# A change to a kernel

A Trainium2 kernel in raw Bass. Each change is traced through the code before it is run; then its result is given, and at the end why.

## The inputs

From the reference program:

~~~python
kernel_name = 'mk_decoder_preln_d1_seqx_r8_7f2920'
~~~

The reference program's inputs, by name, type and shape:

~~~text
x: float32 [2, 512, 128]
ctx_1024: float32 [2, 77, 128]
mask_BxS_ff1: float32 [2, 512]
mask_BxS2_ik0: int32 [2, 77]
L0_attn_Wq: float32 [128, 128]
L0_attn_Wk: float32 [128, 128]
L0_attn_Wv: float32 [128, 128]
L0_attn_Wo: float32 [128, 128]
L0_attn_bo: float32 [128]
L0_attn_gamma: float32 [128]
L0_attn_beta: float32 [128]
L0_xattn_Ws: float32 [128, 128]
L0_xattn_W: float32 [128, 128]
L0_xattn_w: float32 [128, 1]
L0_xattn_b: float32 [1, 128]
L0_xattn_Wcw: float32 [1, 128]
L0_xattn_bcw: float32 [1]
L0_xattn_Wcb: float32 [1, 128]
L0_xattn_bcb: float32 [1]
L0_ffn_gate_w: float32 [128, 8]
L0_ffn_gate_b: float32 [8]
L0_ffn_w1: float32 [8, 128, 256]
L0_ffn_b1: float32 [8, 256]
L0_ffn_w2: float32 [8, 128, 256]
L0_ffn_b2: float32 [8, 256]
L0_ffn_wg: float32 [8, 256, 256]
L0_ffn_bg: float32 [8, 256]
L0_ffn_w3: float32 [8, 256, 128]
L0_ffn_b3: float32 [8, 128]
~~~

## The kernel

This version passes the check below. Parts that the changes do not touch are left out, as marked.

~~~python
from contextlib import ExitStack
import concourse.bass as bass
from concourse import mybir
ALU = mybir.AluOpType
ACT = mybir.ActivationFunctionType
F32 = mybir.dt.float32
F32R = mybir.dt.float32r
I32 = mybir.dt.int32
U32 = mybir.dt.uint32
BF16 = mybir.dt.bfloat16
X = mybir.AxisListType.X
P = 128
# ... lines 13 to 20 left out
SUMS = (4, 3)
LAST = 3
def decoder_layer_program(nc, x, ctx, q_mask, Wq, Wk, Wv, Wo, bo, gamma, beta, Ws, W, w, xb, Wcw, bcw,
                          Wcb, bcb, gate_w, gate_b, w1, b1, w2, b2, wg, bg, w3, b3, out):
    B, L, D = x.shape
    T = ctx.shape[1]
    E, _, FF = w1.shape
    C = L // P
    FC = FF // P
    GROUPS = -(-T // GROUP)
    FIRST = T - (GROUPS - 1) * GROUP
    Q4 = 4
    QT = -(-T // Q4)
    QW = P // Q4
    TP = Q4 * QT
    assert D == P and L == C * P and 0 < FIRST <= GROUP and T % Q4 == 1 and QT <= QW
# ... lines 37 to 41 left out
    XB, WX, WCW, WCB = range(3 * E * FC, 3 * E * FC + 4)
    NROWS = 3 * E * FC + 4
# ... lines 44 to 51 left out
    with ExitStack() as stack:
# ... lines 53 to 56 left out
        bank = [stack.enter_context(nc.psum_tensor(f"bank{i}", [P, 512], F32)) for i in range(8)]
# ... lines 58 to 70 left out
        x_sb, h0, h0bo, xbeta, qE, kE, res, nrm, h0T, qET, kET = carved(
            [(B * C, D), (B, C, D)] + 6 * [(C, D)] + 3 * [(L,)])
        hs, ys, z = carved([(B, NT, ROW), (NT, D), (2, FC, P)])
        ctx_sb = sb("ctx_sb", [T, B, D])
        mask_i = sb("mask_i", [P, B, T], I32)
        wqkvo = sb("wqkvo", [P, 4, D])
        xw = sb("xw", [P, 2, D])
# ... lines 78 to 85 left out
        expert_i = sb("expert_i", [P, E], I32)
        expert_id = sb("expert_id", [P, E])
        minus_half = sb("minus_half", [P, C])
        before_f = sb("before_f", [P, P])
        before = sb("before", [P, P], BF16)
# ... lines 91 to 96 left out
        row_i = sb("row_i", [E, 1], I32)
        row_f = sb("row_f", [E, 1])
        home = sb("home", [P, E])
        over_home = sb("over_home", [P, E])
        pad_row = sb("pad_row", [P, ROW])
        cols = sb("cols", [P, NROWS])
        ctxT = sb("ctxT", [P, B * T])
        WvT = sb("WvT", [P, P])
        WvWo = sb("WvWo", [P, P])
        txtT = sb("txtT", [P, B * T])
        txtT_xb = sb("txtT_xb", [P, T])
        cwcb = sb("cwcb", [P, 2, B, Q4, QT])
        mask_f = sb("mask_f", [P, B, Q4, QT])
        w_pad = sb("w_pad", [P, 2 * QW - 1])
        stats = sb("stats", [P, C, 6])
# ... lines 112 to 126 left out
        h1 = sb("h1", [P, B, C, D])
        h1T = sb("h1T", [P, B, L])
        FT = sb("FT", [P, B, L])
# ... lines 130 to 132 left out
        rho = sb("rho", [P, C, Q4, QT])
# ... lines 134 to 188 left out
        mask_in, attn_w_in, ctx_in, rows_in, ln_rows_in, xw_in, small_in, gate_in = (
            sem(n) for n in ("mask_in", "attn_w_in", "ctx_in", "rows_in", "ln_rows_in", "xw_in", "small_in",
# ... lines 191 to 198 left out
        sum_in = [sem(f"sum_in{i}") for i in range(SUMS[B - 1])]
        over_w_in = [[sem(f"over_w_in{b}_{k}") for k in range(OVER)] for b in range(B)]
        out_stored = sem("out_stored")
        zeroed, ident_ready, consts_ready, rstd_ready, pool_rows = (
            sem(n) for n in ("zeroed", "ident_ready", "consts_ready", "rstd_ready", "pool_rows"))
# ... lines 204 to 207 left out
        v = {n: sem("v_" + n) for n in (
            "cols", "WvT", "WvWo", "txt", "h0", "neg_kmax", "neg_qmax", "AT", "C", "h1", "added",
            "centred", "mask", "rhoT", "exp_in", "wsbs_pre", "x2", "h2", "h2T", "dtop", "probs", "used", "slot", "owner",
            "over_cols", "z", "hT", "we", "weT", "start", "match", "rows", "att", "first")}
        copied = {n: sem("copied_" + n) for n in ("h0T", "kE", "qET", "h1T", "FT")}
        a = {n: sem("a_" + n) for n in (
            "kexp", "qexp", "tanh", "att", "wsbs", "etop", "x2b", "s", "y")}
        t = {n: sem("t_" + n) for n in (
            "cols", "WvWo", "txt", "h0T", "q", "k", "kE", "qET", "AT", "C", "out", "h1T", "FT", "rhoT",
            "rho", "h2T", "gate", "rank", "hT", "up", "g", "y", "over_cols", "weT", "b3", "sum")}
        block = stack.enter_context(nc.Block())
        def text_group(g):
            b, k = divmod(g, GROUPS)
            return b, FIRST + (k - 1) * GROUP if k else 0, GROUP if k else FIRST, g % RING
        def rows_by_act(g):
            if g in (GROUPS + 10, GROUPS + 11):
                return BY_ACT + 1
            return 0 if g in (GROUPS - 4, GROUPS - 3, 2 * GROUPS - 3, 2 * GROUPS - 2) else BY_ACT
        def from_psum(g):
            return GROUPS + 11 <= g < GROUPS + 16
# ... lines 228 to 239 stand in the diff
        end_dve = {(N0 + 7, 0): [0], (N0 + 7, 2): ["max"], (N0 + 8, 2): [2, "sums"], (N0 + 9, 0): [4, "stats"],
                   (N0 + 10, 0): [5], (N0 + 10, 1): [6, 7, "used"], (N0 + 11, 0): [9, 8, "slots"],
                   (N0 + 16, 0): ["we"], (N0 + 16, 1): ["owner"], (N0 + 18, 0): [10], (N0 + 19, 0): [11]}
        def positive(value):
            return not (isinstance(value, int) and value <= 0)
        attention_banks = [bank[0:4], bank[4:7] + [bank[3]]]
        end_bank = [bank[6], bank[7]]
        x1_bank, x2_bank = bank[0:2], bank[2:4]
        hT_bank, y_bank, g_bank = bank[4], bank[5], bank[6]
        sum_bank = [end_bank[B - 1], x1_bank[0], x2_bank[0]]
        SPLIT = 3
        chain_pe = [{0: [0], 5: [6], 6: [9], 8: [11]}, {5: [7]}, {8: [12]}]
        chain_act = [{1: [1], 6: [7]}, {}, {2: [3]}]
        chain_dve = [{2: ["sums"], 3: [4], 5: [5], 6: [7, "used"], 8: ["over_cols", 11], 9: [12]},
                     {0: ["max"], 1: [2], 3: ["stats"], 5: [6], 6: [8, 9, "slots"], 7: ["we", "owner"]}]
# ... lines 255 to 258 left out
        def _(sp):
# ... lines 260 to 263 left out
            sp.dma_start(rows[XB:XB + 1, :], xb).then_inc(rows_in, 16)
# ... lines 265 to 267 left out
            for i, m in enumerate((b1, b2, bg)):
# ... lines 269 to 272 left out
            for i, m in enumerate((bo, gamma, beta)):
                sp.dma_start(ln_rows[:, i, :], m.rearrange("(o d) -> o d", o=1).broadcast_to([P, D]))\
                    .then_inc(ln_rows_in, 16)
            for i, m in enumerate((Ws, W)):
                sp.dma_start(xw[:, i, :], m).then_inc(xw_in, 16)
            for i, m in enumerate((b1, b2, bg)):
# ... lines 279 to 297 left out
            def load_slots(b):
                sp.wait_ge(scattered[b], 16 * TOPK * C)
                for i, tiles in enumerate((slice(0, SPLIT), slice(SPLIT, NT))):
# ... lines 301 to 313 left out
            def load_sums(b):
                sp.wait_ge(start_stored[b], 16)
                for i in sums_in_turn(b):
                    sp.wait_ge(combined[b][i], 16 * len(range(i, SUMMED[b], SUMS[b])))
                    sp.dma_start(sum_rows(b, i), total[b][i][0:L].rearrange("(c p) d -> p c d", p=P))\
                        .then_inc(sum_in[i] if b + 1 == B else sums_in, 16)
            def store_rows(b):
# ... lines 321 to 324 left out
                else:
                    sp.dma_start(rows_out[:, 0:HALF], start_rows[:, b, 0:HALF]).then_inc(out_stored, 16)
# ... lines 327 to 342 left out
        def _(pool):
            nc.gpsimd.memset(ident[:], 0.0).then_inc(zeroed, 1)
            nc.gpsimd.memset(minus_half[:], -0.5).then_inc(consts_ready, 1)
            nc.gpsimd.iota(expert_i[:], pattern=[[1, E]], base=0, channel_multiplier=0)\
                .then_inc(consts_ready, 1)
# ... lines 348 to 350 left out
            pool.wait_ge(consts_ready, 2)
            def rstd_of(var=var_eps, to=rstd):
                nonlocal ln
                pool.wait_ge(var_ready, ln + 1)
                nc.gpsimd.tensor_tensor(to[:], var[:], minus_half[:], ALU.pow)\
                    .then_inc(rstd_ready, 1)
                ln += 1
            def attention_rows(b):
                pool.wait_ge(ln_rows_in, 16 * 3)
                pool.wait_ge(v["h0"], C * (b + 1))
                nc.gpsimd.tensor_tensor(h0bo_of[b], h0[:, b],
                                        ln_rows[:, 0:1, :].broadcast_to([P, C, D]), ALU.add)\
                    .then_inc(pool_rows, 1)
                nc.gpsimd.tensor_tensor(xbeta_of[b], x_sb[:, b * C:(b + 1) * C, :],
                                        ln_rows[:, 2:3, :].broadcast_to([P, C, D]), ALU.add)\
                    .then_inc(pool_rows, 1)
            def route_constants():
                nc.gpsimd.memset(before_f[:], 1.0).then_inc(zeroed, 1)
                nc.gpsimd.memset(lower[:], 1.0).then_inc(zeroed, 1)
                nc.gpsimd.memset(pad_row[:], 0.0).then_inc(zeroed, 1)
                nc.gpsimd.memset(ones_b[:], 1.0).then_inc(route_ready, 1)
                nc.gpsimd.memset(used[:], 0.0).then_inc(route_ready, 1)
                nc.gpsimd.iota(full_i[:], pattern=[[P, FULL]], base=0, channel_multiplier=0)\
                    .then_inc(route_ready, 1)
                nc.gpsimd.iota(row_i[:], pattern=[[0, 1]], base=0, channel_multiplier=1)\
                    .then_inc(route_ready, 1)
                nc.gpsimd.iota(tile_i[:], pattern=[[1, OVER]], base=0, channel_multiplier=0)\
                    .then_inc(route_ready, 1)
                for b in range(B):
                    for k in range(TOPK):
                        nc.gpsimd.iota(hrow[:, b, k, :, TOK].bitcast(I32), pattern=[[P, C]], base=0,
                                       channel_multiplier=1).then_inc(route_ready, 1)
                pool.wait_ge(zeroed, 4)
                nc.gpsimd.affine_select(out=before_f[:], in_=before_f[:], compare_op=ALU.is_ge, fill=0.0,
                                        base=-1, pattern=[[1, P]], channel_multiplier=-1)\
                    .then_inc(route_ready, 1)
                nc.gpsimd.affine_select(out=lower[:], in_=lower[:], compare_op=ALU.is_ge, fill=0.0,
                                        base=-1, pattern=[[1, E], [-1, E]], channel_multiplier=0)\
                    .then_inc(route_ready, 1)
                nc.gpsimd.iota(pad_row[:, TOK:TOK + 1].bitcast(I32), pattern=[[0, 1]], base=L,
                               channel_multiplier=1).then_inc(pad_ready, 2)
# ... lines 392 to 405 left out
            def combine(b, i):
                turn, side = divmod(i, SUMS[b])
                if i == 0:
                    pool.wait_ge(start_stored[b], 16)
                pool.wait_ge(a["y"], b * NT + i + 1)
                if positive(turn):
                    pool.wait_ge(combined[b][side], 16 * turn)
                nc.gpsimd.indirect_dma_start(
                    out=total[b][side],
                    out_offset=bass.IndirectOffsetOnAxis(ap=hs[:, b, i, TOK:TOK + 1].bitcast(U32), axis=0),
                    in_=ys[:, i, :], in_offset=None, compute_op=ALU.add).then_inc(combined[b][side], 16)
# ... lines 417 to 422 stand in the diff
            nc.gpsimd.dma_start(small[:, E:E + 1], bcw.rearrange("(o e) -> o e", o=1).broadcast_to([P, 1]))\
                .then_inc(small_in, 16)
            nc.gpsimd.dma_start(small[:, E + 1:E + 2], bcb.rearrange("(o e) -> o e", o=1)
                                .broadcast_to([P, 1])).then_inc(small_in, 16)
            nc.gpsimd.dma_start(gate_sb[:], gate_w).then_inc(gate_in, 16)
            nc.gpsimd.dma_start(small[:, 0:E], gate_b.rearrange("(o e) -> o e", o=1).broadcast_to([P, E]))\
                .then_inc(gate_in, 16)
# ... lines 430 to 436 stand in the diff
            copy_rows(0)
            scatter(0)
            pool.wait_ge(t["rho"], B * GROUPS)
            nc.gpsimd.iota(token_i, pattern=[[1, L]], base=0, channel_multiplier=0).then_inc(tokens_ready, 1)
            for i in range(SUMMED[0]):
                if i == RSTD_AT:
                    rstd_of()
                if i == ROWS_AT:
                    copy_rows(1)
                if i == SCATTER_AT:
                    scatter(1)
# ... lines 448 to 451 left out
        def _(act):
            for i in (1, 0, 2, 3):
                act.dma_start(wqkvo[:, i, :], (Wq, Wk, Wv, Wo)[i]).then_inc(attn_w_in, 16)
            def attention(b, stage):
                A, Q, K, M = attention_banks[b]
                if stage == 1:
                    act.wait_ge(t["h0T"], b + 1)
                    nc.scalar.copy(h0T[:, :], A[:, :]).then_inc(copied["h0T"], 1)
                if stage == 2:
                    act.wait_ge(t["k"], b + 1)
                    act.wait_ge(v["neg_kmax"], b + 1)
                    nc.scalar.activation(kET[:, :], K[:, :], ACT.Exp, bias=neg_kmax[:, b:b + 1],
                                         accum_out=ksum[:, b:b + 1]).then_inc(a["kexp"], 1)
                if stage == "kE":
                    act.wait_ge(t["kE"], b + 1)
                    nc.scalar.copy(kE[:].rearrange("p c d -> p (c d)"), A[:, :]).then_inc(copied["kE"], 1)
                if stage == "qexp":
                    act.wait_ge(v["neg_qmax"], b + 1)
                    for c in range(C):
                        nc.scalar.activation(qE[:, c, :], Q[:, c * P:(c + 1) * P], ACT.Exp,
                                             bias=neg_qmax[:, b, c:c + 1],
                                             accum_out=qsum[:, b, c:c + 1]).then_inc(a["qexp"], 1)
                if stage == 3 and b == 0:
# ... lines 475 to 493 stand in the diff
                    last = nc.scalar.activation(ring[:, slot, i, :], FT[:, b, :], ACT.Tanh,
                                                bias=txtT[:, b * T + t0 + i:b * T + t0 + i + 1])
                for stage in end:
                    cross_end(0, stage)
                if g == B * GROUPS - 1:
                    up_part(0)
                if n > by_act:
                    act.wait_ge(v["added"], adds_done(g))
                    last = nc.scalar.activation(ring[:, slot, 0:n - by_act, :], ring[:, slot, 0:n - by_act, :],
                                                ACT.Tanh)
                last.then_inc(a["tanh"], 1)
            def cross_end(b, stage):
# ... lines 506 to 509 left out
                if stage == 3:
                    act.wait_ge(v["wsbs_pre"], b + 1)
                    nc.scalar.activation(wsbs[:, b, 0, :], wsbs_pre[:, 0, :], ACT.Tanh, bias=small[:, E:E + 1])
                    nc.scalar.activation(wsbs[:, b, 1, :], wsbs_pre[:, 1, :], ACT.Tanh,
                                         bias=small[:, E + 1:E + 2]).then_inc(a["wsbs"], 1)
# ... lines 515 to 517 left out
            def bias_col(n, row, c):
                b, i = divmod(n, NT)
                if i < E:
                    return cols[:, row * E * FC + i * FC + c:row * E * FC + i * FC + c + 1]
                return over_cols[:, b, row * FC + c, i - E:i - E + 1]
            def up_part(n):
# ... lines 524 to 529 left out
                for c in range(FC):
                    last = nc.scalar.activation(x2b[:, n % 2, c, :], x2_bank[n % 2][:, c * P:(c + 1) * P], ACT.Identity,
                                                bias=bias_col(n, 1, c))
                last.then_inc(a["x2b"], 1)
            def silu_part(n):
# ... lines 535 to 537 left out
                for c in range(FC):
                    last = nc.scalar.activation(s[:, n % 2, c, :], g_bank[:, c * P:(c + 1) * P], ACT.Silu,
                                                bias=bias_col(n, 2, c))
                last.then_inc(a["s"], 1)
            def y_part(n):
                b, i = divmod(n, NT)
                act.wait_ge(t["y"], n + 1)
                if positive(b):
                    act.wait_ge(combined[b - 1][i % SUMS[b - 1]], 16 * (i // SUMS[b - 1] + 1))
                if i < SUMMED[b]:
                    nc.scalar.activation(ys[:, i, :], y_bank[:, 0:D], ACT.Copy,
                                         scale=hs[:, b, i, PROB:PROB + 1]).then_inc(a["y"], 1)
                else:
                    nc.scalar.copy(ys[:, i, :], y_bank[:, 0:D]).then_inc(a["y"], 1)
            for stage in (1, 2, "qexp", 3):
                attention(0, stage)
            for stage in (1, 2, "kE", "qexp"):
# ... lines 555 to 561 stand in the diff
            for g in range(GROUPS, B * GROUPS):
                for stage in end_act[0].get(g, []):
                    cross_end(0, stage)
                tanh_group(g, end_act[1].get(g, []))
            for n in range(TILES + 1):
                if positive(n):
                    silu_part(n - 1)
                for stage in chain_act[0].get(n, []):
                    cross_end(1, stage)
                if n + 1 < TILES:
                    up_part(n + 1)
                if positive(n):
# ... lines 574 to 577 left out
            act.dma_start(out[B - 1].rearrange("(c p) d -> p c d", p=P)[:, HALF:C], start_rows[:, B - 1, HALF:C])\
                .then_inc(out_stored, 16)
        @block.tensor
        def _(pe):
            def transposed(out_ap, in_ap, k):
                return nc.tensor.transpose(out_ap, in_ap, ident[0:k, 0:k])
            def attention(b, stage):
                A, Q, K, M = attention_banks[b]
                if stage == 1:
                    for c in range(C):
                        pe.wait_ge(v["h0"], C * b + c + 1)
                        mm = transposed(A[:, c * P:(c + 1) * P], h0[:, b, c, :], P)
                    mm.then_inc(t["h0T"], 1)
                if stage == "kq":
                    pe.wait_ge(copied["h0T"], b + 1)
                    nc.tensor.matmul(K[:, :], wqkvo[:, 1, :], h0T[:, :], start=True, stop=True)\
# ... lines 594 to 598 left out
                if stage == "kE":
                    pe.wait_ge(a["kexp"], b + 1)
                    for c in range(C):
                        mm = transposed(A[:, c * P:(c + 1) * P], kET[:, c * P:(c + 1) * P], P)
                    mm.then_inc(t["kE"], 1)
                if stage == "qE":
                    pe.wait_ge(a["qexp"], C * (b + 1))
                    for c in range(C):
                        mm = transposed(Q[:, c * P:(c + 1) * P], qE[:, c, :], P)
                    mm.then_inc(t["qET"], 1)
                if stage == "AT":
                    pe.wait_ge(copied["kE"], b + 1)
                    for c in range(C):
                        mm = nc.tensor.matmul(K[:, 0:P], h0[:, b, c, :], kE[:, c, :],
                                              start=(c == 0), stop=(c == C - 1))
                    mm.then_inc(t["AT"], 1)
                if stage == "C":
                    pe.wait_ge(v["AT"], b + 1)
                    nc.tensor.matmul(K[:, P:2 * P], AT[:, b, :], WvWo[:], start=True, stop=True)\
                        .then_inc(t["C"], 1)
                if stage == 5:
                    pe.wait_ge(copied["qET"], b + 1)
                    pe.wait_ge(v["C"], b + 1)
                    for c in range(C):
                        mm = nc.tensor.matmul(A[:, c * P:(c + 1) * P], qET[:, c * P:(c + 1) * P],
                                              Cm[:, b, :], start=True, stop=True)
                    mm.then_inc(t["out"], 1)
# ... lines 626 to 635 stand in the diff
                b, t0, n, slot = text_group(g)
                pe.wait_ge(a["tanh"], g + 1)
                if b and t0 == 0:
                    pe.wait_ge(v["rhoT"], b)
                for i in range(n):
                    q, row = (t0 + i) % Q4, (t0 + i) // Q4
                    mm = nc.tensor.matmul(bank[7][q * QW:(q + 1) * QW, :],
                                          w_pad[:, QW - 1 - row:2 * QW - 1 - row],
                                          ring[:, slot, i, :], start=(row == 0),
                                          stop=(t0 + i + Q4 >= T))
                mm.then_inc(t["rho"], 1)
            def cross_end(b, stage):
# ... lines 648 to 741 left out
            def keep_clock(n, free=bank[1]):
                for _ in range(n):
                    transposed(free[:, 0:P], ident[:], P)
            pe.wait_ge(ident_ready, 1)
            keep_clock(28, bank[5])
            pe.wait_ge(attn_w_in, 64)
            attention(0, 1)
            attention(0, "kq")
# ... lines 750 to 753 left out
            for b in range(B):
                mm = transposed(bank[7][:, NROWS + b * T:NROWS + (b + 1) * T], ctx_sb[:, b, :], T)
            mm.then_inc(t["cols"], 1)
            attention(0, "kE")
            pe.wait_ge(v["cols"], 1)
            nc.tensor.matmul(bank[6][:, 0:P], WvT[:], wqkvo[:, 3, :], start=True, stop=True)\
                .then_inc(t["WvWo"], 1)
            attention(0, "AT")
            attention(0, "qE")
            pe.wait_ge(v["WvWo"], 1)
            attention(0, "C")
            attention(0, 5)
            attention(1, 1)
            pe.wait_ge(xw_in, 32)
            nc.tensor.matmul(bank[7][:, 0:B * T], xw[:, 0, :], ctxT[:], start=True, stop=True)
            for i, col in enumerate((WCW, WCB)):
                mm = nc.tensor.matmul(bank[7][:, (1 + i) * B * T:(2 + i) * B * T],
                                      cols[:, col:col + 1].broadcast_to([P, P]), ctxT[:],
                                      start=True, stop=True)
            mm.then_inc(t["txt"], 1)
            keep_clock(4)
            attention(1, "kq")
            keep_clock(14)
            attention(1, "kE")
            keep_clock(6)
# ... lines 779 to 785 stand in the diff
            keep_clock(20)
            pe.wait_ge(v["txt"], 1)
            for g in range(GROUPS):
                score_group(g)
                for stage in attention_pe.get(g, []):
                    attention(1, stage)
            cross_end(0, 0)
            for g in range(GROUPS, B * GROUPS - 3):
                score_group(g)
                for stage in end_pe.get(g, []):
                    if stage == 10:
# ... lines 797 to 837 left out
        def _(dve):
            links = 0
            def link(ins):
                nonlocal links
                links += 1
                ins.then_inc(chain, 1)
                dve.wait_ge(chain, links)
            def norm_stats(src, moments=moments, var_eps=var_eps):
                for c in range(C):
                    last = nc.vector.bn_stats(stats[:, c, :], src[:, c, :])
                link(last)
                for c in range(C):
                    last = nc.vector.bn_aggr(moments[:, c, :], stats[:, c, :])
                link(last)
                nc.vector.tensor_scalar(var_eps[:], moments[:, :, 1], EPS, None, ALU.add)\
                    .then_inc(var_ready, 1)
            def norm_apply(which, src, dst, block_done=None, moments=moments, rstd=rstd):
                dve.wait_ge(rstd_ready, LN[which] + 1)
                for c in range(C):
                    last = nc.vector.tensor_scalar(dst[:, c, :], src[:, c, :], moments[:, c, 0:1],
                                                   rstd[:, c:c + 1], ALU.subtract, ALU.mult)
                    if block_done is not None:
                        last.then_inc(block_done, 1)
                return last
            def attention(b, stage):
                A, Q, K, M = attention_banks[b]
                xs = x_sb[:, b * C:(b + 1) * C]
                if stage == "stats":
# ... lines 866 to 875 left out
                if stage == "k":
                    dve.wait_ge(t["k"], b + 1)
                    nc.vector.tensor_reduce(neg_kmax[:, b:b + 1], K[:, :], X, ALU.max, negate=True)\
# ... lines 879 to 883 left out
                if stage == "kE":
                    dve.wait_ge(t["kE"], b + 1)
                    nc.vector.tensor_copy(kE[:].rearrange("p c d -> p (c d)"), A[:, :])\
                        .then_inc(copied["kE"], 1)
                if stage == "qE" and b > 0:
                    dve.wait_ge(t["qET"], b + 1)
                    nc.vector.tensor_copy(qET[:, :], Q[:, :]).then_inc(copied["qET"], 1)
# ... lines 891 to 895 left out
                if stage == "AT":
                    dve.wait_ge(t["AT"], b + 1)
                    nc.vector.tensor_copy(AT[:, b, :], K[:, 0:P]).then_inc(v["AT"], 1)
                if stage == "C":
                    dve.wait_ge(t["C"], b + 1)
                    nc.vector.tensor_scalar(Cm[:, b, :], K[:, P:2 * P], rk[:, b:b + 1], float(D) ** -0.5,
                                            ALU.mult, ALU.mult).then_inc(v["C"], 1)
                if stage == 5:
                    dve.wait_ge(t["out"], b + 1)
                    dve.wait_ge(pool_rows, 2 * (b + 1))
                    for c in range(C):
                        last = nc.vector.scalar_tensor_tensor(
                            out=res[:, c, :], in0=A[:, c * P:(c + 1) * P], scalar=rq[:, b, c:c + 1],
                            in1=h0bo_of[b][:, c, :], op0=ALU.mult, op1=ALU.add)
                    link(last)
                    norm_stats(res[:])
                    for c in range(C):
                        last = nc.vector.scalar_tensor_tensor(
                            out=nrm[:, c, :], in0=res[:, c, :], scalar=moments[:, c, 0:1],
                            in1=ln_rows[:, 1, :], op0=ALU.subtract, op1=ALU.mult)
                    last.then_inc(v["centred"], 1)
                if stage == 6:
                    dve.wait_ge(v["centred"], b + 1)
                    dve.wait_ge(rstd_ready, LN[("attn", b)] + 1)
                    for c in range(C):
                        last = nc.vector.scalar_tensor_tensor(
                            out=x1[:, b, c, :], in0=nrm[:, c, :], scalar=rstd[:, c:c + 1],
                            in1=xbeta_of[b][:, c, :], op0=ALU.mult, op1=ALU.add)
                    link(last)
                if stage == 7:
                    norm_stats(x1[:, b])
# ... lines 927 to 939 stand in the diff
                b, t0, n, slot = text_group(g)
                if g >= RING and i == 0:
                    dve.wait_ge(t["rho"], g - RING + 1)
                if from_psum(g):
                    ins = nc.vector.tensor_scalar(ring[:, slot, i, :], attention_banks[b][0][:, :],
                                                  txtT_xb[:, t0 + i:t0 + i + 1], None, ALU.add)
                else:
                    ins = nc.vector.tensor_scalar(ring[:, slot, i, :], FT[:, b, :],
                                                  txtT[:, b * T + t0 + i:b * T + t0 + i + 1], None, ALU.add)
                if i == n - rows_by_act(g) - 1:
                    ins.then_inc(v["added"], 1)
            def cross_end(b, stage):
# ... lines 952 to 955 left out
                if stage == "max":
# ... lines 957 to 959 left out
                    link(nc.vector.tensor_tensor(
                        rho[:], R[:, :].rearrange("p (c q i) -> p c q i", c=C, q=Q4)[:, :, :, 0:QT],
                        mask_f[:, b].unsqueeze(1).broadcast_to([P, C, Q4, QT]), ALU.add))
# ... lines 963 to 966 left out
                if stage == 2:
                    dve.wait_ge(a["att"], b + 1)
                    for i in range(2):
                        last = nc.vector.tensor_tensor(
                            att[:, 1 + i], att[:, 0],
                            cwcb[:, i, b].rearrange("p q i -> p (q i)").unsqueeze(1)
                            .broadcast_to([P, C, TP]), ALU.mult)
                    last.then_inc(v["att"], 1)
                if stage == "sums":
                    dve.wait_ge(v["att"], b + 1)
                    link(nc.vector.tensor_reduce(sums[:].rearrange("p k c -> p (k c)"),
                                                 att[:].rearrange("p k c t -> p (k c) t"), X, ALU.add))
                    link(nc.vector.reciprocal(rden[:], sums[:, 0, :]))
                    nc.vector.tensor_tensor(wsbs_pre[:], sums[:, 1:3, :],
                                            rden[:].unsqueeze(1).broadcast_to([P, 2, C]), ALU.mult)\
                        .then_inc(v["wsbs_pre"], 1)
                if stage == 4:
                    dve.wait_ge(a["wsbs"], b + 1)
                    for c in range(C):
                        last = nc.vector.scalar_tensor_tensor(
                            out=x2[:, b, c, :], in0=h1[:, b, c, :], scalar=wsbs[:, b, 0, c:c + 1],
                            in1=x1[:, b, c, :], op0=ALU.mult, op1=ALU.add)
                    last.then_inc(v["x2"], 1)
                if stage == "stats":
# ... lines 991 to 997 left out
                if stage == 7:
                    dve.wait_ge(t["gate"], b + 1)
                    dve.wait_ge(gate_in, 32)
                    link(nc.vector.tensor_tensor(
                        logits[:], R[:, 0:C * E].rearrange("p (c e) -> p c e", c=C),
                        small[:, 0:E].unsqueeze(1).broadcast_to([P, C, E]), ALU.add))
                    for c in range(C):
                        last = nc.vector.max(top[:, c, :], logits[:, c, :])
                    link(last)
                    nc.vector.tensor_tensor(dtop[:], top[:, :, 1], top[:, :, 0], ALU.subtract)\
                        .then_inc(v["dtop"], 1)
                if stage == "used":
                    for c in range(C):
                        last = nc.vector.max_index(top_i[:, c, :], top[:, c, :], logits[:, c, :])
                    link(last)
                    link(nc.vector.tensor_copy(top_f[:], top_i[:, :, 0:TOPK].rearrange("p c k -> p k c")))
                    link(nc.vector.tensor_tensor(
                        chosen[:], expert_id[:].unsqueeze(1).unsqueeze(1).broadcast_to([P, TOPK, C, E]),
                        top_f[:].unsqueeze(3).broadcast_to([P, TOPK, C, E]), ALU.is_equal))
                    nc.vector.tensor_tensor(used[:, 0:C, :], chosen[:, 0], chosen[:, 1], ALU.add)\
                        .then_inc(v["used"], 1)
                if stage == 8:
                    dve.wait_ge(a["etop"], b + 1)
                    link(nc.vector.tensor_scalar(esum[:], etop[:], 1.0, None, ALU.add))
                    link(nc.vector.reciprocal(hrow[:, b, 0, :, PROB], esum[:]))
                    nc.vector.tensor_tensor(hrow[:, b, 1, :, PROB], etop[:], hrow[:, b, 0, :, PROB], ALU.mult)\
                        .then_inc(v["probs"], 1)
                if stage == "we":
                    dve.wait_ge(v["probs"], b + 1)
                    link(nc.vector.tensor_tensor(
                        weighed[:], chosen[:], hrow[:, b, :, :, PROB].unsqueeze(3).broadcast_to([P, TOPK, C, E]),
                        ALU.mult))
                    nc.vector.tensor_tensor(we[:], weighed[:, 0], weighed[:, 1], ALU.add).then_inc(v["we"], 1)
                if stage == 9:
# ... lines 1032 to 1036 left out
                    link(nc.vector.tensor_reduce(tiles_e[:], tiles_k[:], X, ALU.add))
                    link(nc.vector.tensor_tensor(tiles_below[:], lower[:],
                                                 tiles_e[:].unsqueeze(1).broadcast_to([P, E, E]), ALU.mult))
                    nc.vector.tensor_reduce(first_tile[:], tiles_below[:], X, ALU.add).then_inc(v["first"], 1)
                if stage == "slots":
                    ranks = R[:, P:P + (C + 1) * E].rearrange("p (c e) -> p c e", e=E)
                    dve.wait_ge(v["first"], b + 1)
                    link(nc.vector.tensor_tensor(base[:], first_tile[:], over_home[:], ALU.add))
                    nc.vector.tensor_tensor(place[:], ranks[:, 0:C, :],
                                            home[:].unsqueeze(1).broadcast_to([P, C, E]), ALU.add)
                    link(nc.vector.scalar_tensor_tensor(
                        out=beyond[:], in0=ranks[:, 0:C, :], scalar=float(P),
                        in1=base[:].unsqueeze(1).broadcast_to([P, C, E]), op0=ALU.is_ge, op1=ALU.mult))
                    link(nc.vector.scalar_tensor_tensor(out=place[:], in0=beyond[:], scalar=float(P), in1=place[:],
                                                        op0=ALU.mult, op1=ALU.add))
                    link(nc.vector.tensor_tensor(place_k[:], chosen[:],
                                                 place[:].unsqueeze(1).broadcast_to([P, TOPK, C, E]), ALU.mult))
                    link(nc.vector.tensor_reduce(slot_f[:], place_k[:], X, ALU.add))
                    nc.vector.tensor_copy(slot[:, b], slot_f[:]).then_inc(v["slot"], 1)
                if stage == "owner":
                    link(nc.vector.tensor_tensor(last_tile[:], first_tile[:], tiles_e[:], ALU.add))
# ... lines 1058 to 1060 left out
                    link(nc.vector.tensor_reduce(owner_f[:], passed[:], X, ALU.add))
                    link(nc.vector.tensor_scalar(owner_f[:], owner_f[:], float(E - 1), None, ALU.min))
                    nc.vector.tensor_copy(owner[:, b, :], owner_f[0:1, :]).then_inc(v["owner"], 1)
                    if b == 0:
                        nc.vector.tensor_scalar(owns[:], owner_f[0:E, :], row_f[:], None, ALU.is_equal)\
                            .then_inc(v["owner"], 1)
                    else:
                        link(nc.vector.tensor_tensor(owns_all[:], expert_id[:].unsqueeze(1).broadcast_to([P, OVER, E]),
                                                     owner_f[:].unsqueeze(2).broadcast_to([P, OVER, E]), ALU.is_equal))
                if stage == "over_cols":
                    for r in range(3):
                        last = nc.vector.tensor_tensor(
                            over_parts[:, r], cols[:, r * E * FC:(r + 1) * E * FC].rearrange("p (e c) -> p c e", c=FC)
                            .unsqueeze(2).broadcast_to([P, FC, OVER, E]),
                            owns_all[:].unsqueeze(1).broadcast_to([P, FC, OVER, E]), ALU.mult)
                    link(last)
                    nc.vector.tensor_reduce(over_cols[:, b].rearrange("p r k -> p (r k)"),
                                            over_parts[:].rearrange("p r c k e -> p (r c k) e"), X, ALU.add)\
# ... lines 1079 to 1082 left out
                if stage == 12:
                    dve.wait_ge(t["b3"], b + 1)
                    for c in range(C):
                        last = nc.vector.scalar_tensor_tensor(
                            out=start_rows[:, b, c, :], in0=R[:, c * P:(c + 1) * P],
                            scalar=wsbs[:, b, 1, c:c + 1], in1=x2[:, b, c, :], op0=ALU.add, op1=ALU.add)
                    last.then_inc(v["start"], 1)
# ... lines 1090 to 1093 left out
            def match_last():
# ... lines 1095 to 1097 left out
                for j in range(LAST):
                    ins = nc.vector.tensor_scalar(match[:, j, :], token_f, last_token[:, j:j + 1],
                                                  hs[:, b, NT - LAST + j, PROB:PROB + 1], ALU.is_equal, ALU.mult)
                ins.then_inc(v["match"], 1)
            def add_sums(b):
                dve.wait_ge(sums_in, 16 * SUMS[b])
                for i in range(1, SUMS[b]):
                    ins = nc.vector.tensor_tensor(start_rows[:, b], start_rows[:, b], sum_rows(b, i), ALU.add)
                    if i + 1 < SUMS[b]:
                        link(ins)
                return ins
            def add_last_sums(b):
                first, second, late = sums_in_turn(b)
                rows_of = sum_rows(b, first)
                tile_sums = [sum_bank[j][:, :].rearrange("p (c d) -> p c d", c=C) for j in range(LAST)]
# ... lines 1113 to 1124 stand in the diff
                        .then_inc(v["rows"], 1)
            def route_constants():
                dve.wait_ge(route_ready, 7 + TOPK * B)
# ... lines 1128 to 1136 stand in the diff
                dve.wait_ge(a["x2b"], n + 1)
                if positive(n - 1):
                    dve.wait_ge(t["g"], n - 1)
                for c in range(FC):
                    b1_col = cols[:, i * FC + c:i * FC + c + 1] if i < E else over_cols[:, b, c, i - E:i - E + 1]
                    last = nc.vector.scalar_tensor_tensor(out=z[:, n % 2, c, :], in0=x1_bank[n % 2][:, c * P:(c + 1) * P],
                                                          scalar=b1_col, in1=x2b[:, n % 2, c, :],
                                                          op0=ALU.add, op1=ALU.mult)
                last.then_inc(v["z"], 1)
            def tile_hT(n):
                dve.wait_ge(t["hT"], n + 1)
# ... lines 1148 to 1160 stand in the diff
                    dve.wait_ge(t["cols"], 1)
# ... lines 1162 to 1175 stand in the diff
                        nc.vector.tensor_scalar(mask_f[:, b, :, 0:QT - 1], mask_f[:, b, :, 0:QT - 1],
# ... lines 1177 to 1184 stand in the diff
                    attention(1, "k")
                if stage == 7:
                    attention(1, "q")
                if stage == "kE":
                    dve.wait_ge(t["WvWo"], 1)
                    nc.vector.tensor_copy(WvWo[:], bank[6][:, 0:P]).then_inc(v["WvWo"], 1)
                if stage == 8:
                    attention(1, "AT")
                    attention(1, "r")
                    dve.wait_ge(v["cols"], 1)
                    nc.vector.tensor_copy(w_pad[:, QW - 1:QW], cols[:, WX:WX + 1])
                    dve.wait_ge(t["txt"], 1)
                    for b in range(B):
                        for i in range(2):
                            at = (1 + i) * B * T + b * T
                            nc.vector.tensor_copy(
                                cwcb[:, i, b, :, 0:QT - 1],
                                bank[7][:, at:at + full].rearrange("p (i q) -> p q i", q=Q4))
# ... lines 1203 to 1218 stand in the diff
                        cross_end(0, stage)
                    add_row(g, i)
            tile_hT(0)
            tile_hT(1)
            cross_end(0, 12)
            tile_z(0)
            cross_end(1, 0)
            for n in range(TILES):
                if positive(n):
                    tile_z(n)
                for stage in chain_dve[0].get(n, []):
                    cross_end(1, stage)
# ... lines 1231 to 1263 left out
~~~

## The check

Each version is built for the chip and then run in the instruction-level simulator with its race detector on. The run must end, and the outputs must be finite and agree with the reference within bounds. A version can fail by a data race, a semaphore race, a deadlock, NaN or inf, wrong values, a read of memory that it has not written, or a refusal by the build. The simulator fills memory that was never written with NaN and refuses most reads of bytes that still belong to an earlier tile.

## Change 1, to the kernel above

~~~diff
--- before.py
+++ after.py
@@ -228,12 +228,13 @@
         def sum_rows(b, i):
             return start_rows[:, b] if i == 0 else x2[:, b] if i > TOPK else hrow[:, b, i - 1, :, 0:D]
         HALF = C // 2
+        TOKEN_HALVES = (slice(0, HALF * P), slice(HALF * P, C * P))
         def sums_in_turn(b):
             return [(SUMMED[b] + k) % SUMS[b] for k in range(SUMS[b])]
         def adds_done(g):
             return g - g // GROUPS
         attention_pe = {0: [5], 11: [8], 13: [9]}
-        attention_dve = {(2, 0): ["qE"], (6, 2): [5], (9, 1): [6], (12, 1): [7], (14, 0): [8], (15, 1): ["h1T"], (18, 0): [9]}
+        attention_dve = {(2, 0): ["C", "qE"], (6, 2): [5], (9, 1): [6], (12, 1): [7], (14, 0): [8], (15, 1): ["h1T"], (18, 0): [9]}
         N0 = GROUPS
         end_pe = {N0 + 5: [6, 7], N0 + 7: [9], N0 + 14: [10], N0 + 15: [11]}
         end_act = [{N0 + 3: [1], N0 + 9: [7]}, {N0 + 4: [3]}]
@@ -417,6 +418,7 @@
             ln = 0
             nc.gpsimd.dma_start(mask_i[:], q_mask.rearrange("(o b) t -> o b t", o=1)
                                 .broadcast_to([P, B, T])).then_inc(mask_in, 16)
+            route_constants()
             rstd_of()
             rstd_of(var_in1, rstd_in1)
             attention_rows(0)
@@ -430,7 +432,6 @@
             attention_rows(1)
             rstd_of()
             rstd_of()
-            route_constants()
             rstd_of()
             rstd_of()
             rstd_of()
@@ -475,19 +476,21 @@
                     act.wait_ge(t["qET"], b + 1)
                     nc.scalar.copy(qET[:, :], Q[:, :]).then_inc(copied["qET"], 1)
                 if stage == 8 and b == 0:
-                    act.wait_ge(t["h1T"], b + 1)
-                    nc.scalar.copy(h1T[:, b, :], M[:, :]).then_inc(copied["h1T"], 1)
+                    for i, half in enumerate(TOKEN_HALVES):
+                        act.wait_ge(t["h1T"], i + 1)
+                        nc.scalar.copy(h1T[:, b, half], (M, K)[i][:, half]).then_inc(copied["h1T"], 1)
                 if stage == 9 and b == 0:
-                    act.wait_ge(t["FT"], b + 1)
                     act.wait_ge(v["cols"], 1)
                     act.wait_ge(small_in, 16 * 2)
-                    nc.scalar.activation(FT[:, b, :], A[:, :], ACT.Identity, bias=cols[:, XB:XB + 1])\
-                        .then_inc(copied["FT"], 1)
+                    for i, half in enumerate(TOKEN_HALVES):
+                        act.wait_ge(t["FT"], i + 1)
+                        nc.scalar.activation(FT[:, b, half], (A, M)[i][:, half], ACT.Identity, bias=cols[:, XB:XB + 1])\
+                            .then_inc(copied["FT"], 1)
             def tanh_group(g, end=()):
                 b, t0, n, slot = text_group(g)
                 by_act = rows_by_act(g)
                 if g == GROUPS:
-                    act.wait_ge(copied["FT"], 2)
+                    act.wait_ge(copied["FT"], 3)
                 if g >= RING:
                     act.wait_ge(t["rho"], g - RING + 1)
                 for i in range(n - by_act, n):
@@ -555,7 +558,7 @@
                 attention(1, stage)
             for stage in (8, 9):
                 attention(0, stage)
-            act.wait_ge(copied["FT"], 1)
+            act.wait_ge(copied["FT"], 2)
             act.wait_ge(v["txt"], 1)
             for g in range(GROUPS):
                 tanh_group(g)
@@ -626,10 +629,17 @@
                 if stage == 8:
                     for c in range(C):
                         pe.wait_ge(v["h1"], C * b + c + 1)
-                        mm = transposed(M[:, c * P:(c + 1) * P], h1[:, b, c, :], P)
-                    mm.then_inc(t["h1T"], 1)
-                if stage == 9:
-                    pe.wait_ge(copied["h1T"], b + 1)
+                        to = K if b == 0 and c >= HALF else M
+                        mm = transposed(to[:, c * P:(c + 1) * P], h1[:, b, c, :], P)
+                        if c + 1 == C or b == 0 and c + 1 == HALF:
+                            mm.then_inc(t["h1T"], 1)
+                if stage == 9 and b == 0:
+                    for i, half in enumerate(TOKEN_HALVES):
+                        pe.wait_ge(copied["h1T"], i + 1)
+                        nc.tensor.matmul((A, M)[i][:, half], xw[:, 1, :], h1T[:, b, half], start=True, stop=True)\
+                            .then_inc(t["FT"], 1)
+                if stage == 9 and b > 0:
+                    pe.wait_ge(copied["h1T"], b + 2)
                     nc.tensor.matmul(A[:, :], xw[:, 1, :], h1T[:, b, :], start=True, stop=True)\
                         .then_inc(t["FT"], 1)
             def score_group(g):
@@ -779,7 +789,6 @@
             attention(1, "AT")
             keep_clock(6)
             attention(0, 8)
-            keep_clock(6)
             attention(0, 9)
             attention(1, "C")
             attention(1, "qE")
@@ -927,13 +936,13 @@
                 if stage == 8:
                     norm_apply(("x", b), x1[:, b], h1[:, b], v["h1"])
                 if stage == "h1T" and b > 0:
-                    dve.wait_ge(t["h1T"], b + 1)
+                    dve.wait_ge(t["h1T"], b + 2)
                     nc.vector.tensor_copy(h1T[:, b, :], M[:, :]).then_inc(copied["h1T"], 1)
                 if stage == 9:
                     if b > 0:
                         nc.vector.tensor_scalar(txtT_xb[:], txtT[:, b * T:(b + 1) * T], cols[:, XB:XB + 1], None, ALU.add)\
                             .then_inc(v["txt"], 1)
-                        dve.wait_ge(t["FT"], b + 1)
+                        dve.wait_ge(t["FT"], b + 2)
                         nc.vector.tensor_scalar(FT[:, b, :], A[:, :], cols[:, XB:XB + 1], None,
                                                 ALU.add).then_inc(copied["FT"], 1)
             def add_row(g, i):
@@ -1113,12 +1122,12 @@
                 dve.wait_ge(sum_in[first], 16)
                 dve.wait_ge(t["sum"], 1)
                 link(nc.vector.tensor_tensor(rows_of, rows_of, tile_sums[0], ALU.add))
-                dve.wait_ge(sum_in[second], 16)
-                link(nc.vector.tensor_tensor(rows_of, rows_of, sum_rows(b, second), ALU.add))
                 dve.wait_ge(t["sum"], 2)
                 link(nc.vector.tensor_tensor(rows_of, rows_of, tile_sums[1], ALU.add))
                 dve.wait_ge(t["sum"], 3)
                 link(nc.vector.tensor_tensor(rows_of, rows_of, tile_sums[2], ALU.add))
+                dve.wait_ge(sum_in[second], 16)
+                link(nc.vector.tensor_tensor(rows_of, rows_of, sum_rows(b, second), ALU.add))
                 dve.wait_ge(sum_in[late], 16)
                 for half in (slice(0, HALF), slice(HALF, C)):
                     nc.vector.tensor_tensor(start_rows[:, b, half], sum_rows(b, late)[:, half], rows_of[:, half], ALU.add)\
@@ -1128,9 +1137,7 @@
                 nc.vector.tensor_copy(before[:], before_f[:])
                 nc.vector.tensor_copy(full_f[:], full_i[:])
                 nc.vector.tensor_copy(tile_f[:], tile_i[:])
-                link(nc.vector.tensor_copy(row_f[:], row_i[:]))
-                nc.vector.tensor_scalar(home[:], expert_id[:], float(P), None, ALU.mult)
-                nc.vector.tensor_scalar(over_home[:], expert_id[:], -1.0, float(E - 1), ALU.mult, ALU.add)
+                nc.vector.tensor_copy(row_f[:], row_i[:])
             def tile_z(n):
                 b, i = divmod(n, NT)
                 dve.wait_ge(t["up"], 2 * n + 2)
@@ -1148,13 +1155,26 @@
                 if positive(n - 1):
                     dve.wait_ge(t["up"], 2 * (n - 1))
                 nc.vector.tensor_copy(hT[:, n % 2, :], hT_bank[:, 0:P]).then_inc(v["hT"], 1)
-            attention(0, "stats")
-            attention(0, 0)
-            attention(1, "stats")
             nc.vector.memset(w_pad[:], 0.0)
             nc.vector.memset(cwcb[:], 0.0)
             link(nc.vector.memset(mask_f[:], PAD))
+            dve.wait_ge(consts_ready, 2)
+            link(nc.vector.tensor_copy(expert_id[:], expert_i[:]))
+            nc.vector.tensor_scalar(home[:], expert_id[:], float(P), None, ALU.mult)
+            nc.vector.tensor_scalar(over_home[:], expert_id[:], -1.0, float(E - 1), ALU.mult, ALU.add)
+            attention(0, "stats")
+            route_constants()
+            attention(0, 0)
+            attention(1, "stats")
             full = (QT - 1) * Q4
+            dve.wait_ge(mask_in, 16)
+            for b in range(B):
+                nc.vector.tensor_scalar(mask_f[:, b, :, 0:QT - 1],
+                                        mask_i[:, b, 0:full].rearrange("p (i q) -> p q i", q=Q4),
+                                        -1.0, 1.0, ALU.mult, ALU.add)
+                last = nc.vector.tensor_scalar(mask_f[:, b, 0, QT - 1:QT], mask_i[:, b, full:T],
+                                               -1.0, 1.0, ALU.mult, ALU.add)
+            last.then_inc(v["mask"], 1)
             for stage in (1, "k", "q", "kE", "r", "AT", "C", 5, 6, 7, 8, 9):
                 attention(0, stage)
                 if stage == "q":
@@ -1162,14 +1182,6 @@
                     nc.vector.tensor_copy(cols[:], bank[7][:, 0:NROWS])
                     nc.vector.tensor_copy(ctxT[:], bank[7][:, NROWS:NROWS + B * T])
                     nc.vector.tensor_copy(WvT[:], bank[7][:, 256:384]).then_inc(v["cols"], 1)
-                    dve.wait_ge(mask_in, 16)
-                    for b in range(B):
-                        nc.vector.tensor_scalar(mask_f[:, b, :, 0:QT - 1],
-                                                mask_i[:, b, 0:full].rearrange("p (i q) -> p q i", q=Q4),
-                                                -1.0, 1.0, ALU.mult, ALU.add)
-                        last = nc.vector.tensor_scalar(mask_f[:, b, 0, QT - 1:QT], mask_i[:, b, full:T],
-                                                       -1.0, 1.0, ALU.mult, ALU.add)
-                    last.then_inc(v["mask"], 1)
                 if stage == "AT":
                     dve.wait_ge(v["mask"], 1)
                     for b in range(B):
@@ -1177,8 +1189,6 @@
                                                 NEG, None, ALU.mult)
                         nc.vector.tensor_scalar(mask_f[:, b, 0, QT - 1:QT], mask_f[:, b, 0, QT - 1:QT],
                                                 NEG, None, ALU.mult)
-                    dve.wait_ge(consts_ready, 2)
-                    nc.vector.tensor_copy(expert_id[:], expert_i[:])
                 if stage == "C":
                     attention(1, 0)
                 if stage == 5:
@@ -1203,16 +1213,14 @@
                             nc.vector.tensor_copy(cwcb[:, i, b, 0, QT - 1:QT],
                                                   bank[7][:, at + full:at + T])
                     nc.vector.tensor_copy(txtT[:], bank[7][:, 0:B * T]).then_inc(v["txt"], 1)
-                    route_constants()
-                    attention(1, "C")
             dve.wait_ge(v["txt"], 1)
-            dve.wait_ge(copied["FT"], 1)
+            dve.wait_ge(copied["FT"], 2)
             for g in range(1, GROUPS):
                 for i in range(GROUP - rows_by_act(g)):
                     for stage in attention_dve.get((g, i), []):
                         attention(1, stage)
                     add_row(g, i)
-            dve.wait_ge(copied["FT"], 2)
+            dve.wait_ge(copied["FT"], 3)
             for g in range(GROUPS + 1, B * GROUPS):
                 for i in range(GROUP - rows_by_act(g)):
                     for stage in end_dve.get((g, i), []):
~~~

### Trace

1. Hunks in order.
 - TOKEN_HALVES is defined as two column slices of C*P. With `sum_bank[j][:, :].rearrange("p (c d) -> p c d", c=C)` over 512-wide banks, C is 4, so HALF is 2 and the slices are 0:256 and 256:512. `attention_dve` (2,0) gains "C".
 - Pool `route_constants()` moves ahead of the first `rstd_of()`.
 - ACT stages 8 and 9 for b=0 run per half over banks M, K, A, M. The counts on t/copied "h1T" and "FT" change.
 - ACT waits on copied FT become 2 and 3.
 - PE stage 8 splits b=0 over M and K. PE stage 9 splits over A and M.
 - One `keep_clock(6)` goes.
 - DVE waits on t h1T and t FT become b + 2.
 - `add_last_sums` adds the second partial last but one.
 - DVE `route_constants` loses one link and the home and over_home lines.
 - The DVE preamble is reordered: memsets, expert_id, home, route constants, mask conversion.
 - The old mask, expert_id, route_constants and attention(1,"C") places are removed.

2. Semaphore totals for the halves. PE b=0: `if c + 1 == C or b == 0 and c + 1 == HALF` fires at c=1 and c=3, giving t h1T = 2. For b=1 it fires at c=3 only, giving 3. ACT waits 1 and 2, and DVE waits b+2 = 3. copied h1T gets 2 from ACT and 1 from DVE; PE waits 1, 2, then 3. t FT gets 2 then 3, with waits 1, 2 on ACT and 3 on DVE. copied FT gets 2 from ACT and 1 from DVE, with waits 2, 2, 3, 3. Every printed wait matches its count.

3. Could a wait be met by the wrong increment, since ACT and DVE both raise copied FT? DVE's increment is at (18,0), after its own `dve.wait_ge(copied["FT"], 2)`, so both ACT increments precede it. For copied h1T, DVE's increment follows t h1T >= 3. PE reaches that only in attention(1, 8) after group 11, past its own waits for 1 and 2. No substitution is possible.

4. PSUM banks for b=0: A=0, Q=1, K=2, M=3. PE puts c=0,1 into bank 3 and c=2,3 into bank 2. ACT starts on `(M, K)[0]` = bank 3 at t h1T 1, while PE may still be writing bank 2. The PSUM page of the Trainium skill makes a same-bank, same-quadrant overlap of two engines an error; these are different banks. At t h1T 2, ACT reads bank 2 while PE writes bank 0 (FT half 0, after copied h1T 1). PE's FT half 1 writes bank 3, columns 256:512, only after copied h1T 2, so both ACT reads are over. ACT may then be reading bank 0, which is again another bank. Each pair is separated by bank or by a wait.

5. Is bank 2 still in use when the transposes enter columns 256:512? Its earlier users are K for ACT's kexp, DVE's kmax, the AT matmul (0:P) and the C matmul (P:2P). PE waited on a["kexp"] in "kE", on v["AT"] in "C" and on v["C"] in stage 5, all earlier on its queue. DVE's kmax precedes the v["neg_kmax"] that kexp needed. Bank 0 was last read by DVE's stage 5 of b=0, which precedes v["h1"] through links. Both are free.

6. Accumulate flags: the second FT matmul has start=True and clears bits in bank 3. The page says only bits are cleared, and the h1T half there was already copied. Later, attention(1, 8) writes bank 3 after group 11's score. That needed a["tanh"], which ACT raises only after its FT reads. Ordered.

7. The removed `keep_clock(6)` wrote only bank 1, carried no increment and guarded nothing.

8. attention(1,"C") on DVE at (2,0). PE order is attention(1,"AT"), (0,8), (0,9), (1,"C"), (1,"qE"), `keep_clock(20)`, score_group(0), then (1,5), which waits for copied qET 2 and v C 2. Does PE block at (1,5) while DVE needs PE for (2,0)? DVE must finish group 1's add rows first, then `dve.wait_ge(t["C"], 2)`, already satisfiable before score_group(0). "qE" already sat at (2,0), so PE already needed DVE to reach that point; "C" is adjacent and adds no later dependence. The stages run before add_row(2, 0). Score group 0 depends on ACT's tanh, with no need of DVE's group 2. No cycle.

9. Does bank 6, columns 128:256, survive until that read? PE writes bank 5 (qE), bank 1 (keep_clock) and bank 7 (scores) meanwhile; (1,5) writes bank 4 and waits for v C. cross_end(0, 0) comes after the loop. `rk[:, 1:2]` comes from "r" at stage 8, long before. Intact.

10. Pool's early route_constants: `pool.wait_ge(zeroed, 4)` is met by ident, before_f, lower and pad_row, all Pool memsets. route_ready receives 5 + TOPK*B + 2, which is DVE's 7 + TOPK*B. DVE waits for it after attention(0,"stats"), and the printed Pool lines need nothing from DVE by then. The mask DMA is issued just before, so `dve.wait_ge(mask_in, 16)` is met too. Lines 392 to 405 and the allocation of hrow are left out; no printed line shows hrow sharing bytes with an early buffer.

11. DVE preamble. mask_f's memset is linked before the mask conversion. `consts_ready` 2 covers minus_half and expert_i. The expert_id copy is linked before home and over_home read it. row_f loses its link: does "owner" read it safely? Many links of later DVE instructions lie between, starting with norm_stats of attention(1,"stats"), and VectorE is strict FIFO by the tensor engine page, so a later completion covers it. before, full_f and tile_f stand likewise. v["mask"] 1 still precedes the NEG multiply at "AT", and `full` is set before use.

12. Var and rstd order: attention(0,"stats"), (0,0), (1,"stats") keep their order, and Pool's first two rstd calls keep theirs. The route constants between them touch neither moments nor stats.

13. `add_last_sums`: rows_of receives tile sums 0, 1, 2, then the second partial, each linked, with `sum_in[second]` waited directly before its use. It is the same sum in another order, so only rounding moves. The t["sum"] 2 and 3 waits now come before the sum_in[second] wait; no printed line makes the sum matmuls depend on the moved add.

14. Weighing: counts, banks and queue orders all close on printed lines. The riskiest new access is PE's FT half into bank 3 beside ACT's read of the other half of that bank, closed by `pe.wait_ge(copied["h1T"], i + 1)`, which for i=1 demands both ACT copies. The remaining doubt is in left-out lines, chiefly hrow's placement. The version is expected to pass.

Verdict before the run: it passes the check (chance of passing: 87 in 100).

### Result

The version passed the check. It also gave the right result on a Trainium2 chip.

## Why change 1 passed

A near version failed with a data race:

~~~text
PsumBankConflict: PSUM bank conflict (core 0): Activation READ(bank3) and the earlier PE WRITE(bank3) both use PSUM bank 3, partitions 0-31, and nothing orders them: the earlier instruction is PE instruction #112 and engine Activation is only synchronized with PE instructions through #111.
Prior Instruction I-1299 :  PE Matmult wait:S[v_h1]>=3 out=[dt.float32@bank3_set+256:[[512, 128], [1, 128]]] in=[dt.float32@ident_set:[[128, 128], [1, 128]], dt.float32@h1_set+256:[[1024, 128], [1, 128]]] start_tensor_calc=True stop_tensor_calc=True is_transpose=True tile_size=(128, 128) tile_position=(0, 0) 
[cut]
~~~

From that version to this one:

~~~diff
--- before.py
+++ after.py
@@ -479,5 +479,5 @@
                     for i, half in enumerate(TOKEN_HALVES):
                         act.wait_ge(t["h1T"], i + 1)
-                        nc.scalar.copy(h1T[:, b, half], M[:, half]).then_inc(copied["h1T"], 1)
+                        nc.scalar.copy(h1T[:, b, half], (M, K)[i][:, half]).then_inc(copied["h1T"], 1)
                 if stage == 9 and b == 0:
                     act.wait_ge(v["cols"], 1)
@@ -485,5 +485,5 @@
                     for i, half in enumerate(TOKEN_HALVES):
                         act.wait_ge(t["FT"], i + 1)
-                        nc.scalar.activation(FT[:, b, half], A[:, half], ACT.Identity, bias=cols[:, XB:XB + 1])\
+                        nc.scalar.activation(FT[:, b, half], (A, M)[i][:, half], ACT.Identity, bias=cols[:, XB:XB + 1])\
                             .then_inc(copied["FT"], 1)
             def tanh_group(g, end=()):
@@ -630,5 +630,6 @@
                     for c in range(C):
                         pe.wait_ge(v["h1"], C * b + c + 1)
-                        mm = transposed(M[:, c * P:(c + 1) * P], h1[:, b, c, :], P)
+                        to = K if b == 0 and c >= HALF else M
+                        mm = transposed(to[:, c * P:(c + 1) * P], h1[:, b, c, :], P)
                         if c + 1 == C or b == 0 and c + 1 == HALF:
                             mm.then_inc(t["h1T"], 1)
@@ -636,5 +637,5 @@
                     for i, half in enumerate(TOKEN_HALVES):
                         pe.wait_ge(copied["h1T"], i + 1)
-                        nc.tensor.matmul(A[:, half], xw[:, 1, :], h1T[:, b, half], start=True, stop=True)\
+                        nc.tensor.matmul((A, M)[i][:, half], xw[:, 1, :], h1T[:, b, half], start=True, stop=True)\
                             .then_inc(t["FT"], 1)
                 if stage == 9 and b > 0:
~~~

The easiest place to break is the first half copy on ACT. `act.wait_ge(t["h1T"], i + 1)` lets it read `M` (bank 3) after two transposes, while PE goes on to the third. `to = K if b == 0 and c >= HALF else M` sends that transpose to bank 2, and `(M, K)[i][:, half]` reads it there.

In the near version all four transposes wrote `M`. The message's PE write waits on `S[v_h1]>=3` and lands at `bank3_set+256`: that is c=2. ACT was synchronized only through #111, PE's write being #112. The ACT instruction is cut off; it is likely the first half's `nc.scalar.copy`. Disjoint columns do not help: the PSUM page keeps engines apart by bank and quadrant, and the message says the same of bank 3, partitions 0-31.

FT is split likewise. With `A[:, half]` for both halves, PE's second matmul could meet ACT's read in bank 0 (not run as the first failure). Here `(A, M)[i][:, half]` puts the second in bank 3, after `pe.wait_ge(copied["h1T"], i + 1)` has required both copies.

Before the change, bank 3 was safe because `t["h1T"]` rose once, after all four transposes.

The trace in hindsight. Step 4 decided it: it paired each ACT read with the PE write beside it and found different banks or a wait, exactly the separation the near version lacked. Steps 5 and 6 rightly closed the earlier users of banks 2 and 0 and the reuse of bank 3.



Recounted: `t["h1T"]` reaches 2, then 3; `route_ready` gets 5 + TOPK*B + 2.

Step 11 relied partly on the left-out body of the "stats" stage, though the printed links of stage 5 suffice. Step 10's doubt about hrow's placement, also unprinted, caused no failure in this run.

To carry over. When a PSUM result is split so that one engine reads a half while TensorE writes the next, check that the halves lie in different banks or are ordered by a wait; disjoint columns of one bank do not suffice in the same quadrant.
